# A change to a kernel

A Trainium2 kernel in Tile for eight cores. Each change is traced through the code before it is run; then its result is given, and at the end why.

## The inputs

From the reference program:

~~~python
kernel_name = 'mk_recurrent_d1_jaxref_r8_22ec8c'
~~~

The reference program's inputs, by name, type and shape, before any split over the cores:

~~~text
L0_attn_x: bfloat16 [4, 1024, 128]
L0_attn_Wqkv: bfloat16 [384, 128]
L0_attn_Wout: bfloat16 [128, 128]
L0_ffn_wqkv: bfloat16 [2, 128, 1536]
L0_ffn_q_scale: bfloat16 [2, 64]
L0_ffn_k_scale: bfloat16 [2, 64]
L0_ffn_wo: bfloat16 [2, 512, 128]
L0_ffn_ln_g: bfloat16 [2, 128]
L0_ffn_ln_b: bfloat16 [2, 128]
L0_ffn_w1: bfloat16 [2, 128, 682]
L0_ffn_b1: bfloat16 [2, 682]
L0_ffn_w2: bfloat16 [2, 341, 128]
L0_ffn_b2: bfloat16 [2, 128]
~~~

## The kernel

This version passes the check below.

~~~python
import contextlib
import numpy as np
import ml_dtypes
import concourse.bass as bass
from concourse import mybir
AF = mybir.ActivationFunctionType
ALU = mybir.AluOpType
BF = mybir.dt.bfloat16
H = mybir.dt.float16
F32 = mybir.dt.float32
I32 = mybir.dt.int32
TK = 640
HID = 341
B_START = 384
KC = ((0, 384), (384, 640))
QC = ((64, 384), (384, 640))
WINS = ((0, 1, 2, 3, 4), (5, 6, 7, 8))
TILES = ((0, 1, 2), (3, 4))
CH = (128, 128, 85)
def input_shard_spec():
    return {"L0_attn_x": (("core_a", "core_b"), None, None)}
def _tables():
    t = np.arange(TK, dtype=np.float64)
    half = np.arange(0, 64, 2, dtype=np.float64)
    ang = (1.0 / 10000.0 ** (half / 64.0))[:, None] * t[None, :]
    base = (half + 0.4 * 64) / (1.4 * 64)
    s = base[:, None] ** ((t - TK // 2) / 32.0)[None, :]
    rep = lambda m: np.tile(m, (4, 1))
    rot = np.stack([rep(np.cos(ang)), rep(np.sin(ang))], 1).astype(np.float16)
    stab = np.stack([rep(s), rep(1.0 / s)], 1).astype(np.float32)
    inv8 = 1.0 / 10000.0 ** (np.arange(0, 8, 2, dtype=np.float64) / 8.0)
    d = np.arange(128) % 8
    ang8 = inv8[d // 2][:, None] * t[None, :]
    sign = np.where(d % 2 == 0, -1.0, 1.0)[:, None]
    rope = np.stack([np.cos(ang8), np.sin(ang8) * sign], 1).astype(np.float16)
    NEG = -1.0e30
    r = np.arange(64)[:, None]
    c = np.arange(64)[None, :]
    band = np.concatenate([np.where(r >= c, 0.0, NEG), np.where(r <= c, 0.0, NEG)], 0)
    blk1 = np.where((r <= c) & (r // 32 == c // 32), 0.0, NEG)
    blk = np.concatenate([blk1, blk1], 0)
    eye = np.eye(128)
    sw = np.arange(128) ^ 1
    perm = np.zeros((128, 128))
    perm[np.arange(128), sw] = 1.0
    cen = eye - 1.0 / 128
    clo = cen.copy()
    clo[64:] = 0
    chi = cen.copy()
    chi[:64] = 0
    hot = np.zeros((128, 4))
    hot[np.arange(128), np.arange(128) // 32] = 1.0
    m4 = np.zeros((128, 4))
    m4[np.arange(128), (np.arange(128) % 32) // 8] = 1.0
    sel = np.zeros((128, 4, 128))
    for k in range(4):
        for h in range(4):
            sel[4 * k + h, k, 32 * h:32 * h + 32] = 1.0
    cb = np.concatenate([eye, band, blk, hot, m4, sel.reshape(128, 512)], 1).astype(ml_dtypes.bfloat16)
    ch = np.concatenate([eye, clo, chi, perm], 1).astype(np.float16)
    return rot, stab, rope, cb, ch
def kernel(tc, ins, outs):
    nc = tc.nc
    rot_np, stab_np, rope_np, cb_np, ch_np = _tables()
    rot_d = nc.inline_tensor(rot_np, name="rot_tab")
    stab_d = nc.inline_tensor(stab_np, name="stab_tab")
    rope_d = nc.inline_tensor(rope_np, name="rope_tab")
    cb_d = nc.inline_tensor(cb_np, name="cb_tab")
    ch_d = nc.inline_tensor(ch_np, name="ch_tab")
    V, S, G, P = nc.vector, nc.scalar, nc.gpsimd, nc.tensor
    SY = nc.sync
    with contextlib.ExitStack() as es:
        cst = es.enter_context(tc.sbuf_pool(name="cst", bufs=1))
        pools = [es.enter_context(tc.psum_pool(name=f"ps{i}", bufs=b)) for i, b in enumerate((4, 3, 1))]
        cache = {}
        def tl(name, shape, dt):
            if name not in cache:
                cache[name] = cst.tile(list(shape), dt, name=name)
            return cache[name]
        def bank(i, shape=(128, 512), dt=F32):
            return pools[i].tile(list(shape), dt, name=f"pb{i}")
        x = ins["L0_attn_x"]
        xab = tl("xab", [128, 2, 5, 128], BF)
        G.memset(xab[0:64, 0, 0, :], 0.0)
        SY.dma_start(out=xab[:, 1, :, :], in_=x[0, B_START:1024, :].rearrange("(j p) c -> p j c", p=128))
        S.dma_start(out=xab[:, 0, 1:5, :], in_=x[0, 64:576, :].rearrange("(j p) c -> p j c", p=128))
        SY.dma_start(out=xab[64:128, 0, 0, :], in_=x[0, 0:64, :])
        prow = tl("prow", [4, 64], BF)
        SY.dma_start(out=prow[0:2, :], in_=ins["L0_ffn_q_scale"][:, :])
        SY.dma_start(out=prow[2:4, :], in_=ins["L0_ffn_k_scale"][:, :])
        cb = tl("cb", [128, 776], BF)
        S.dma_start(out=cb[:], in_=cb_d[:, :])
        ident, band, blkm = cb[:, 0:128], cb[:, 128:192], cb[:, 192:256]
        hot, m4c = cb[:, 256:260], cb[:, 260:264]
        sel16 = cb[0:16, 264:776].rearrange("p (k d) -> p k d", k=4)
        ch = tl("ch", [128, 512], H)
        SY.dma_start(out=ch[:], in_=ch_d[:, :])
        identh, clo, chi, perm = (ch[:, 128 * i:128 * i + 128] for i in range(4))
        wst = tl("wst", [128, 2, 512], BF)
        wv = [tl(f"wv{l}", [128, 512], BF) for l in range(2)]
        SY.dma_start(out=wst[:].rearrange("p a b -> p (a b)"), in_=ins["L0_ffn_wqkv"][0, :, 0:1024])
        rot = tl("rot", [128, 2, TK], H)
        S.dma_start(out=rot[:], in_=rot_d[:, :, :])
        lrow = tl("lrow", [2, 3, 128], BF)
        for i, nm in enumerate(["L0_ffn_ln_g", "L0_ffn_ln_b", "L0_ffn_b2"]):
            SY.dma_start(out=lrow[:, i, :], in_=ins[nm][:, :])
        b1row = tl("b1row", [2, 682], BF)
        SY.dma_start(out=b1row[:], in_=ins["L0_ffn_b1"][:, :])
        S.dma_start(out=wv[0][:], in_=ins["L0_ffn_wqkv"][0, :, 1024:1536])
        stab = tl("stab", [128, 2, TK], F32)
        SY.dma_start(out=stab[:], in_=stab_d[:, :, :])
        wo, w1, w2 = [], [], []
        for l in range(2):
            wo.append(tl(f"wo{l}", [128, 4, 128], BF))
            w1.append(tl(f"w1{l}", [128, 682], BF))
            w2.append(tl(f"w2{l}", [128, 3, 128], BF))
        wa = tl("wa", [128, 4, 128], BF)
        rope = tl("rope", [128, 2, TK], H)
        def load_layer(l):
            SY.dma_start(out=wo[l][:], in_=ins["L0_ffn_wo"][l].rearrange("(c p) d -> p c d", p=128))
            SY.dma_start(out=w1[l][:], in_=ins["L0_ffn_w1"][l])
            SY.dma_start(out=w2[l][:, 0:2, :], in_=ins["L0_ffn_w2"][l, 0:256, :].rearrange("(c p) d -> p c d", p=128))
            SY.dma_start(out=w2[l][0:85, 2, :], in_=ins["L0_ffn_w2"][l, 256:341, :])
        load_layer(0)
        SY.dma_start(out=wa[:, 0:3, :], in_=ins["L0_attn_Wqkv"][:, :].rearrange("(c p) d -> p c d", p=128))
        SY.dma_start(out=wa[:, 3, :], in_=ins["L0_attn_Wout"][:, :])
        SY.dma_start(out=rope[:], in_=rope_d[:, :, :])
        SY.dma_start(out=wv[1][:], in_=ins["L0_ffn_wqkv"][1, :, 1024:1536])
        load_layer(1)
        hotone = tl("hotone", [128, 1], BF)
        V.memset(hotone[:], 1.0)
        fl2 = tl("fl2", [128, 2], F32)
        V.memset(fl2[:], 1.0)
        V.memset(fl2[0:64, 0:1], 0.0)
        vt, vs = {}, {}
        for l in range(2):
            for s in range(2):
                n = len(TILES[s])
                vt[l, s] = tl(f"vt{l}{s}", [128, n, 8, 65], H)
                vs[l, s] = tl(f"vs{l}{s}", [128, 2, 8, 65], H)
                G.memset(vt[l, s][:, :, :, 64:65], 1.0)
        G.memset(vt[1, 0][0:64, 0, :, :], 0.0)
        def rsqrt(out, v, n, tag, E=None):
            E = E or V
            sh = tl(f"rs_i{tag}", [128, n], I32)
            y = tl(f"rs_y{tag}", [128, n], F32)
            t = tl(f"rs_t{tag}", [128, n], F32)
            V.tensor_scalar(sh[:], v.bitcast(I32), 1, None, op0=ALU.logical_shift_right)
            V.tensor_scalar(y[:].bitcast(I32), sh[:], -1.0, float(0x5F3759DF), op0=ALU.mult, op1=ALU.add)
            if E is G:
                hv = tl(f"rs_h{tag}", [128, n], F32)
                V.tensor_scalar(hv[:], v, -0.5, None, op0=ALU.mult)
                for k in range(2):
                    G.tensor_tensor(t[:], y[:], y[:], op=ALU.mult)
                    G.tensor_tensor(t[:], t[:], hv[:], op=ALU.mult)
                    G.tensor_scalar(t[:], t[:], 1.5, None, op0=ALU.add)
                    G.tensor_tensor(out if k == 1 else y[:], t[:], y[:], op=ALU.mult)
                return
            for k in range(2):
                V.tensor_tensor(t[:], y[:], y[:], op=ALU.mult)
                V.scalar_tensor_tensor(t[:], t[:], -0.5, v, op0=ALU.mult, op1=ALU.mult)
                V.scalar_tensor_tensor(out if k == 1 else y[:], t[:], 1.5, y[:], op0=ALU.add, op1=ALU.mult)
        half = V.snap(V.partition_id() % 2)
        xt = tl("xt", [128, 5, 128], BF)
        V.tensor_copy(xt[:].unsqueeze(1), xab[:, bass.ds(half, 1), :, :])
        flag = tl("flag", [128, 1], F32)
        V.tensor_copy(flag[:], fl2[:, bass.ds(half, 1)])
        V.tensor_copy(vt[0, 0][:, 0, :, 64:65], flag[:].unsqueeze(1).broadcast_to([128, 8, 1]))
        hT, xT = {}, {}
        for l in range(2):
            for s in range(2):
                n = KC[s][1] - KC[s][0]
                hT[l, s] = tl(f"hT{l}{s}", [128, n + 1], H)
                xT[l, s] = tl(f"xT{l}{s}", [128, n], H)
        G.memset(hT[0, 0][64:128, 0:1], 0.0)
        for s in range(2):
            k0, k1 = KC[s]
            n, nt, j0 = k1 - k0, len(TILES[s]), TILES[s][0]
            st = tl(f"st{s}", [128, nt, 6], F32)
            mv = tl(f"mv{s}", [128, nt, 2], F32)
            for j in range(nt):
                V.bn_stats(st[:, j, :], xt[:, j0 + j, :])
            for j in range(nt):
                V.bn_aggr(mv[:, j, :], st[:, j, :])
            vv = tl(f"vv{s}", [128, nt], F32)
            V.tensor_scalar(vv[:], mv[:, :, 1], 1e-5, None, op0=ALU.add)
            rs0 = tl(f"lnr{s}", [128, nt], F32)
            rsqrt(rs0[:], vv[:], nt, f"ln{s}")
            if s == 0:
                V.tensor_tensor(rs0[:, 0:1], rs0[:, 0:1], flag[:], op=ALU.mult)
            xn = tl(f"xn{s}", [128, nt, 128], H)
            pt = bank(s, (128, n), H)
            for j in range(nt):
                V.tensor_scalar(xn[:, j, :], xt[:, j0 + j, :], mv[:, j, 0:1], rs0[:, j:j + 1], op0=ALU.subtract, op1=ALU.mult)
                P.transpose(pt[:, 128 * j:128 * j + 128], xn[:, j, :], identh)
            if s == 0:
                V.tensor_copy(hT[0, 0][64:128, 1:n + 1], pt[64:128, 0:n])
            else:
                V.tensor_copy(hT[0, 1][64:128, 1:n], pt[64:128, 0:n - 1])
                G.tensor_copy(hT[0, 1][64:128, 0:1], hT[0, 0][64:128, 384:385])
            S.copy(hT[0, s][0:64, 0:n], pt[0:64, 0:n])
            S.copy(xT[0, s][:], pt[:, 0:n])
        pc = bank(1)
        prx = tl("prx", [4, 2, 4, 32], BF)
        for hh in range(2):
            V.tensor_copy(prx[:, hh], prow[:, 32 * hh:32 * hh + 32].unsqueeze(1).broadcast_to([4, 4, 32]))
            P.matmul(pc[:, 4 * hh:4 * hh + 4], lhsT=prx[:, hh].rearrange("p a b -> p (a b)"), rhs=ident[0:4, 0:4], start=True, stop=True)
        for i in range(3):
            P.matmul(pc[:, 8 + 2 * i:10 + 2 * i], lhsT=lrow[:, i, :], rhs=ident[0:2, 0:2], start=True, stop=True)
        qsc = tl("qsc", [128, 14], F32)
        V.tensor_copy(qsc[:], pc[:, 0:14])
        qsn = tl("qsn", [128, 4], F32)
        V.tensor_scalar(qsn[:], pc[:, 4:8], -1.0, None, op0=ALU.mult)
        lnb = tl("lnb", [128, 2], BF)
        V.tensor_copy(lnb[:], pc[:, 10:12])
        rtab = {}
        def make_rtab(l):
            for kk in range(2):
                c0 = qsc[:, 2 * kk + l:2 * kk + l + 1]
                c1 = qsc[:, 4 + 2 * kk + l:5 + 2 * kk + l]
                c1n = qsn[:, 2 * kk + l:2 * kk + l + 1]
                r = tl(f"rtab{l}{kk}", [128, 2, 2, TK], H)
                rtab[l, kk] = r
                for i, (tb, cc) in enumerate([(0, c0), (0, c1), (1, c0), (1, c1n)]):
                    if l == 0 and kk == 0:
                        S.activation(r[:, i // 2, i % 2, :], rot[:, tb, :], AF.Copy, scale=cc)
                    else:
                        V.tensor_scalar(r[:, i // 2, i % 2, :], rot[:, tb, :], cc, None, op0=ALU.mult)
        wqk = []
        def prep_w(l):
            r = tl(f"wqk{l}", [128, 2, 2, 256], BF)
            for kk in (1, 0):
                for hh in range(2):
                    (V if l == 0 else G).tensor_copy(r[:, kk, hh, :].rearrange("p (h i) -> p h i", i=32),
                                  wst[:, kk, :].rearrange("p (h i) -> p h i", i=64)[:, :, 32 * hh:32 * hh + 32])
            wqk.append(r)
        w1g, b1c = [], []
        def prep_ffn(l):
            wg = tl(f"w1g{l}", [128, 682], H)
            G.tensor_scalar(wg[:], w1[l][:], qsc[:, 8 + l:9 + l], None, op0=ALU.mult)
            w1g.append(wg)
            pb = bank(1)
            for i in range(6):
                off = (i // 3) * HID + (i % 3) * 128
                m = CH[i % 3]
                P.matmul(pb[0:m, i:i + 1], lhsT=b1row[:, off:off + m], rhs=ident[0:2, l:l + 1], start=True, stop=False)
                P.matmul(pb[0:m, i:i + 1], lhsT=w1[l][:, off:off + m], rhs=lnb[:, l:l + 1], start=False, stop=True)
            bc = tl(f"b1c{l}", [128, 6], F32)
            for i in range(2):
                V.tensor_copy(bc[:, 3 * i:3 * i + 2], pb[:, 3 * i:3 * i + 2])
                V.tensor_copy(bc[0:85, 3 * i + 2:3 * i + 3], pb[0:85, 3 * i + 2:3 * i + 3])
            b1c.append(bc)
        b2r = tl("b2r", [2, 128], BF)
        sel1 = tl("sel1", [2, 128], BF)
        ro = {}
        xm = {}
        acts_e, acts_g = ([], []), ([], [])
        for l in range(2):
            for s in range(2):
                n = KC[s][1] - KC[s][0]
                ro[l, s, 1, 0] = tl(f"rk{l}{s}0", [128, 2, (384, 320)[s]], BF)
                ro[l, s, 1, 1] = tl(f"rk{l}{s}1", [128, 2, (384, 320)[s]], BF)
                ro[l, s, 0, 0] = tl(f"rq{s}0", [128, 2, n], BF)
                ro[l, s, 0, 1] = tl(f"rq{s}1", [128, 2, n], BF)
                xm[l, s] = tl(f"xm{l}{s}", [128, 1 + QC[s][1] - QC[s][0]], H)
        for g in range(2):
            G.memset(ro[1, 0, 1, g][:, :, 0:64], 0.0)
        for l in range(2):
            G.memset(xm[l, 0][:, 0:1], 0.0)
        def attention(l, s):
            k0, k1 = KC[s]
            q0, q1 = QC[s]
            nk, nq = k1 - k0, q1 - q0
            nt = len(TILES[s])
            h = hT[l, s]
            start = {0: q0 - k0, 1: (q0 - k0 if l else 0)}
            raw, sq, sm = {}, {}, {}
            order = [(1, 0), (0, 0), (1, 1), (0, 1)]
            for (kk, g) in order:
                a = start[kk]
                rw = tl(f"raw{s}{kk}{g}", [128, 2, nk], H)
                for hh in range(2):
                    ps = bank(s)
                    P.matmul(ps[:, a:nk], lhsT=wqk[l][:, kk, hh, 128 * g:128 * g + 128], rhs=h[:, a:nk], start=True, stop=True)
                    S.copy(rw[:, hh, a:nk], ps[:, a:nk])
                raw[kk, g] = rw
                q_ = tl(f"sq{s}{kk}{g}", [128, 2, nk], BF)
                if a:
                    G.memset(q_[:, :, 0:a], 1.0)
                V.tensor_tensor(q_[:, :, a:nk], rw[:, :, a:nk], rw[:, :, a:nk], op=ALU.mult)
                sq[kk, g] = q_
                yield
            pn = bank(s)
            for j in range(nt):
                for kk in range(2):
                    for g in range(2):
                        for hh in range(2):
                            c = 16 * j + 8 * kk + 4 * g
                            P.matmul(pn[:, c:c + 4], lhsT=sq[kk, g][:, hh, 128 * j:128 * j + 128], rhs=hot, start=hh == 0, stop=hh == 1)
            n2 = tl(f"n2{s}", [128, 16 * nt], F32)
            V.tensor_scalar(n2[:], pn[:, 0:16 * nt], 1e-24, None, op0=ALU.max)
            rn = tl(f"rn{s}", [128, 16 * nt], BF)
            rsqrt(rn[:], n2[:], 16 * nt, f"qk{s}", G)
            yield
            for j in range(nt):
                pv = bank(s)
                r0 = 64 if (l == 1 and s == 0 and j == 0) else 0
                P.matmul(pv[r0:128, :], lhsT=h[:, 128 * j + r0:128 * j + 128], rhs=wv[l][:], start=True, stop=True)
                S.copy(vt[l, s][r0:128, j, :, 0:64], pv[r0:128, :].rearrange("p (h d) -> p h d", h=8))
            if s == 0:
                SY.dma_start(out=vs[l, 0][0:64], in_=vt[l, 0][64:128, 0:2])
                SY.dma_start(out=vs[l, 0][64:128], in_=vt[l, 0][0:64, 1:3])
            else:
                SY.dma_start(out=vs[l, 1][0:64, 0], in_=vt[l, 0][64:128, 2])
                SY.dma_start(out=vs[l, 1][0:64, 1], in_=vt[l, 1][64:128, 0])
                SY.dma_start(out=vs[l, 1][64:128], in_=vt[l, 1][0:64])
            yield
            for (kk, g) in order:
                a = start[kk]
                A = tl(f"mA{s}{kk}{g}", [128, 2, nk], H)
                B = tl(f"mB{s}{g}", [128, 2, nk], H)
                C = A
                tab = rtab[l, kk]
                V.tensor_tensor(A[:, :, a:nk], raw[kk, g][:, :, a:nk], tab[:, 0, :, k0 + a:k1], op=ALU.mult)
                V.tensor_tensor(B[:, :, a:nk], raw[kk, g][:, :, a:nk], tab[:, 1, :, k0 + a:k1], op=ALU.mult)
                (G if g else V).tensor_tensor(C[:, :, a:nk], A[:, :, a:nk], B[:, ::-1, a:nk], op=ALU.add)
                sm[kk, g] = C
            prt = bank(s, (16, nk), BF)
            for j in range(nt):
                P.transpose(prt[:, 128 * j:128 * j + 128], rn[:, 16 * j:16 * j + 16], ident)
            rnT = tl(f"rnT{s}", [16, nk], BF)
            S.copy(rnT[:], prt[:])
            yield
            pe = {}
            kofs = 0 if s == 0 else 64
            nw = len(WINS[s])
            for g in range(2):
                for kk in (1, 0):
                    a = start[kk]
                    pr = bank(s)
                    P.matmul(pr[:, a:nk], lhsT=sel16[:, 2 * kk + g, :], rhs=rnT[:, a:nk], start=True, stop=True)
                    rs = tl(f"rs{s}{kk}", [128, nk], BF)
                    V.tensor_tensor(rs[:, a:nk], pr[:, a:nk], stab[:, kk, k0 + a:k1], op=ALU.mult)
                    of = kofs if kk else 0
                    V.tensor_tensor(ro[l, s, kk, g][:, :, of + a:of + nk], sm[kk, g][:, :, a:nk], rs[:, a:nk].unsqueeze(1).broadcast_to([128, 2, nk - a]), op=ALU.mult)
                if s == 1:
                    G.tensor_copy(ro[l, 1, 1, g][:, :, 0:64], ro[l, 0, 1, g][:, :, 320:384])
                yield
                n = 64 * nw
                for hs in ((0, 1, 2, 3),) if s == 0 else ((0, 1), (2, 3)):
                    pss = {i: bank(s) for i in hs}
                    for i in hs:
                        P.matmul(pss[i][:, 0:n], lhsT=ident, rhs=band.unsqueeze(1).broadcast_to([128, nw, 64]), start=True, stop=True)
                    for wi, w in enumerate(WINS[s]):
                        kc = 64 * w - (0 if s == 0 else 320)
                        qc = 64 * (w + 1) - k0
                        for hh in range(2):
                            for i in hs:
                                rr = slice(32 * i, 32 * i + 32)
                                P.matmul(pss[i][:, 64 * wi:64 * wi + 64], lhsT=ro[l, s, 1, g][rr, hh, kc:kc + 128], rhs=ro[l, s, 0, g][rr, hh, qc:qc + 64],
                                         start=False, stop=True, skip_group_check=True, tile_position=(32 * i, 0))
                    for i in hs:
                        e = tl(f"pe{s}{g}{i}", [128, n], BF)
                        acts_e[l].append(S.activation(e[:], pss[i][:, 0:n], AF.Exp, scale=8.0))
                        pe[g, i] = e
                yield
            yield "B"
            oT = tl(f"oT{s}", [128, 4, nq], H)
            def av(ji):
                j = TILES[s][ji]
                po = [bank(s) for _ in range(2)]
                lo = 64 if j == 0 else 0
                for g in range(2):
                    for i in range(4):
                        for half_ in ((1,) if j == 0 else (0, 1)):
                            w = 2 * j - 1 + half_
                            wi = w - WINS[s][0]
                            if half_:
                                v_ = vt[l, s][:, ji, 4 * g + i, :]
                            else:
                                v_ = vs[l, s][:, ji - 1 if s == 0 else ji, 4 * g + i, :]
                            P.matmul(po[g][64 * half_:64 * half_ + 64, 65 * i:65 * i + 65], lhsT=pe[g, i][:, 64 * wi:64 * wi + 64], rhs=v_, start=True, stop=True)
                rd = tl(f"rd{s}{ji}", [128, 2, 4, 1], F32)
                ot = tl(f"ot{s}{ji}", [128, 2, 4, 64], H)
                for g in range(2):
                    pov = po[g][lo:128, 0:260].rearrange("p (h d) -> p h d", h=4)
                    V.reciprocal(rd[lo:128, g], pov[:, :, 64:65])
                    V.tensor_tensor(ot[lo:128, g], pov[:, :, 0:64], rd[lo:128, g].broadcast_to([128 - lo, 4, 64]), op=ALU.mult)
                return ot, lo
            def back(ji, ot, lo):
                j = TILES[s][ji]
                m = 128 - lo
                ptr = bank(s, (128, 4, 128), H)
                for c in range(4):
                    P.transpose(ptr[:, c, 0:m], ot[lo:128, c // 2, 2 * (c % 2):2 * (c % 2) + 2, :].rearrange("p a b -> p (a b)"), identh[lo:128, lo:128])
                c0 = 128 * j + lo - q0
                S.copy(oT[:, :, c0:c0 + m], ptr[:, :, 0:m])
            prev = None
            for ji in range(nt):
                cur = av(ji)
                if prev is not None:
                    back(ji - 1, *prev)
                prev = cur
                yield
            back(nt - 1, *prev)
            pm = bank(s)
            for c in range(4):
                P.matmul(pm[:, 0:nq], lhsT=wo[l][:, c, :], rhs=oT[:, c, :], start=c == 0, stop=False)
            P.matmul(pm[:, 0:nq], lhsT=identh, rhs=xT[l, s][:, q0 - k0:nk], start=False, stop=True)
            V.tensor_copy(xm[l, s][:, 1:1 + nq], pm[:, 0:nq])
            if s == 0:
                V.tensor_copy(xm[l, 1][:, 0:1], pm[:, nq - 1:nq])
            yield
        def ffn(l, s):
            k0, k1 = KC[s]
            q0, q1 = QC[s]
            nq = q1 - q0
            nt = len(TILES[s])
            z = xm[l, s]
            pc_ = bank(s)
            P.matmul(pc_[:, 0:nq], lhsT=clo, rhs=z[:, 1:1 + nq], start=True, stop=False)
            P.matmul(pc_[:, 0:nq], lhsT=chi, rhs=z[:, 0:nq], start=False, stop=True)
            s2 = tl(f"s2{s}", [128, nq], BF)
            S.activation(s2[:], pc_[:, 0:nq], AF.Square)
            hc = tl(f"hc{s}", [128, nq], H)
            S.copy(hc[:], pc_[:, 0:nq])
            tiles = [(j, max(128 * j, q0), 128 * j + 128) for j in TILES[s]]
            pvv = bank(s)
            for ji, (j, a, b) in enumerate(tiles):
                P.matmul(pvv[128 - (b - a):128, ji:ji + 1], lhsT=s2[:, a - q0:b - q0], rhs=hotone[:], start=True, stop=True)
            va = tl(f"va{s}", [128, nt], F32)
            if s == 0:
                V.memset(va[0:64, 0:1], 1.0)
                V.tensor_scalar(va[64:128, 0:1], pvv[64:128, 0:1], 1.0 / 128, 1e-5, op0=ALU.mult, op1=ALU.add)
                V.tensor_scalar(va[:, 1:3], pvv[:, 1:3], 1.0 / 128, 1e-5, op0=ALU.mult, op1=ALU.add)
            else:
                V.tensor_scalar(va[:], pvv[:, 0:nt], 1.0 / 128, 1e-5, op0=ALU.mult, op1=ALU.add)
            rsd = tl(f"rsd{s}", [128, nt], H)
            rsqrt(rsd[:], va[:], nt, f"f{s}", G)
            yield
            prs = bank(s)
            for ji, (j, a, b) in enumerate(tiles):
                lo = 128 - (b - a)
                P.matmul(prs[:, a - q0:b - q0], lhsT=rsd[lo:128, ji:ji + 1].broadcast_to([b - a, 128]), rhs=identh[lo:128, lo:128], start=True, stop=True)
            hn = tl(f"hn{s}", [128, nq], H)
            V.tensor_tensor(hn[:], prs[:, 0:nq], hc[:], op=ALU.mult)
            yield
            acts = []
            for c in range(3):
                m = CH[c]
                pg, pa = bank(s), bank(s)
                P.matmul(pg[0:m, 0:nq], lhsT=w1g[l][:, HID + 128 * c:HID + 128 * c + m], rhs=hn[:], start=True, stop=True)
                P.matmul(pa[0:m, 0:nq], lhsT=w1g[l][:, 128 * c:128 * c + m], rhs=hn[:], start=True, stop=True)
                gl = tl(f"gl{s}{c % 2}", [128, nq], BF)
                acts_g[l].append(S.activation(gl[0:m], pg[0:m, 0:nq], AF.Gelu, bias=b1c[l][0:m, 3 + c:4 + c]))
                ac = tl(f"ac{s}{c}", [128, nq], BF)
                V.scalar_tensor_tensor(ac[0:m], pa[0:m, 0:nq], b1c[l][0:m, c:c + 1], gl[0:m], op0=ALU.add, op1=ALU.mult)
                acts.append(ac)
                yield
            if l == 0:
                px = bank(s)
                for c in range(3):
                    P.matmul(px[:, 0:nq], lhsT=w2[0][0:CH[c], c, :], rhs=acts[c][0:CH[c], :], start=c == 0, stop=False)
                P.matmul(px[:, 0:nq], lhsT=identh, rhs=z[:, 1:1 + nq], start=False, stop=True)
                b2c = qsc[:, 12:13]
                h1 = hT[1, s]
                o = q0 - k0
                if s == 0:
                    V.memset(h1[64:128, 64:65], 0.0)
                    V.tensor_scalar(hT[1, 1][64:128, 0:1], px[64:128, nq - 1:nq], b2c[64:128], None, op0=ALU.add)
                V.tensor_scalar(h1[64:128, o + 1:o + nq], px[64:128, 0:nq - 1], b2c[64:128], None, op0=ALU.add)
                S.activation(h1[0:64, o:o + nq], px[0:64, 0:nq], AF.Identity, bias=b2c[0:64])
                S.activation(xT[1, s][:, o:o + nq], px[:, 0:nq], AF.Identity, bias=b2c)
                yield
                return
            py = bank(s, (128, nt, 128))
            th = tl(f"th{s}", [128, nt, 128], BF)
            u = tl(f"u{s}", [128, nt, 128], BF)
            rs_ = res[s]
            for ji, (j, a, b) in enumerate(tiles):
                lo = 128 - (b - a)
                o = py[lo:128, ji, :]
                for c in range(3):
                    P.matmul(o, lhsT=acts[c][0:CH[c], a - q0:b - q0], rhs=w2[1][0:CH[c], c, :], start=c == 0, stop=False)
                P.matmul(o, lhsT=z[:, 1 + a - q0:1 + b - q0], rhs=ident, start=False, stop=False)
                P.matmul(o, lhsT=sel1[:, 0:b - a], rhs=b2r[:], start=False, stop=True)
            parts = [(slice(0, 128), slice(0, 2))] if s else [(slice(64, 128), slice(0, 1)), (slice(0, 128), slice(1, 3))]
            for pp, js in parts:
                jx = slice(TILES[s][0] + js.start, TILES[s][0] + js.stop)
                S.activation(th[pp, js, :], py[pp, js, :], AF.Tanh, scale=0.5)
                V.scalar_tensor_tensor(u[pp, js, :], th[pp, js, :], 1.0, py[pp, js, :], op0=ALU.add, op1=ALU.mult)
                V.tensor_tensor(u[pp, js, :], u[pp, js, :], shalf[s][pp, js, :], op=ALU.mult)
                V.tensor_tensor(rs_[pp, js, :], u[pp, js, :], xt[pp, jx, :], op=ALU.add)
            yield
        waT = tl("waT", [128, 4, 128], BF)
        waP = tl("waP", [128, 2, 128], BF)
        shalf = [tl(f"shalf{s}", [128, len(TILES[s]), 128], H) for s in range(2)]
        res = [tl(f"res{s}", [128, len(TILES[s]), 128], BF) for s in range(2)]
        G.memset(res[0][0:64, 0, :], 0.0)
        def branch_w():
            pw = bank(2)
            for c in range(4):
                P.matmul(pw[:, 128 * c:128 * c + 128], lhsT=wa[:, c, :], rhs=ident, start=True, stop=True)
            V.tensor_copy(waT[:], pw[:].rearrange("p (c d) -> p c d", c=4))
            pw2 = bank(2)
            for c in range(2):
                P.matmul(pw2[:, 128 * c:128 * c + 128], lhsT=wa[:, c, :], rhs=perm, start=True, stop=True)
            V.tensor_copy(waP[:], pw2[:, 0:256].rearrange("p (c d) -> p c d", c=2))
        def branch(s):
            k0, k1 = KC[s]
            q0, q1 = QC[s]
            nq = q1 - q0
            nt = len(TILES[s])
            xq = xT[0, s][:, q0 - k0:k1 - k0]
            br = []
            for c in range(2):
                ta = tl(f"bta{s}{c}", [128, 2, nq], H)
                for i in range(2):
                    pp = bank(2)
                    P.matmul(pp[:, 0:nq], lhsT=(waT, waP)[i][:, c, :], rhs=xq, start=True, stop=True)
                    V.tensor_tensor(ta[:, i, :], pp[:, 0:nq], rope[:, i, q0:q1], op=ALU.mult)
                rr_ = tl(f"brot{s}{c}", [128, nq], H)
                G.tensor_tensor(rr_[:], ta[:, 0, :], ta[:, 1, :], op=ALU.add)
                br.append(rr_)
                yield
            qx = tl(f"qx{s}", [128, 4, nq], H)
            for j in range(4):
                V.tensor_scalar(qx[:, j, :], br[0][:], m4f[:, j:j + 1], None, op0=ALU.mult)
            bv = tl(f"bv{s}", [128, nt, 16, 9], H)
            G.memset(bv[:, :, :, 8:9], 1.0)
            pvb = bank(2, (128, nt, 128))
            tiles = [(j, max(128 * j, q0), 128 * j + 128) for j in TILES[s]]
            for ji, (j, a, b) in enumerate(tiles):
                P.matmul(pvb[128 - (b - a):128, ji, :], lhsT=xT[0, s][:, a - k0:b - k0], rhs=waT[:, 2, :], start=True, stop=True)
            parts = [(slice(0, 128), slice(0, 2))] if s else [(slice(64, 128), slice(0, 1)), (slice(0, 128), slice(1, 3))]
            for pp, js in parts:
                S.copy(bv[pp, js, :, 0:8], pvb[pp, js, :].rearrange("p j (h d) -> p j h d", h=16))
            yield
            boT = tl(f"boT{s}", [128, nq], BF)
            for ji, (j, a, b) in enumerate(tiles):
                lo = 128 - (b - a)
                bp = tl(f"bp{ji % 2}", [128, 4, 4, 64], BF)
                for g in range(4):
                    ps = bank(2, (128, 4, 64))
                    P.matmul(ps[lo:128], lhsT=ident[lo:128, lo:128], rhs=blkm[lo:128].unsqueeze(1).broadcast_to([128 - lo, 4, 64]), start=True, stop=True)
                    for p_ in range(lo // 64, 2):
                        c0 = 128 * j + 64 * p_ - q0
                        P.matmul(ps[64 * p_:64 * p_ + 64], lhsT=br[1][32 * g:32 * g + 32, c0:c0 + 64], rhs=qx[32 * g:32 * g + 32, :, c0:c0 + 64], start=False, stop=True, skip_group_check=True, tile_position=(32 * g, 64 * p_))
                    acts_e[s].append(S.activation(bp[lo:128, g], ps[lo:128], AF.Exp, scale=float(8 ** -0.5)))
                yield
                bo = tl(f"bo{s}{ji}", [128, 128], H)
                for p_ in range(lo // 64, 2):
                    pp = slice(64 * p_, 64 * p_ + 64)
                    po = bank(2, (128, 16, 9))
                    for hd in range(16):
                        P.matmul(po[pp, hd, :], lhsT=bp[pp, hd // 4, hd % 4, :], rhs=bv[pp, ji, hd, :], start=True, stop=True)
                    rd = tl(f"brd{s}{ji}{p_}", [128, 16, 1], F32)
                    V.reciprocal(rd[pp], po[pp, :, 8:9])
                    V.tensor_tensor(bo[pp, :].rearrange("p (h d) -> p h d", h=16), po[pp, :, 0:8], rd[pp].broadcast_to([64, 16, 8]), op=ALU.mult)
                pbt = bank(2, (128, 128), H)
                P.transpose(pbt[:, lo:128], bo[lo:128, :], identh[lo:128, lo:128])
                S.copy(boT[:, a - q0:b - q0], pbt[:, lo:128])
                yield
            pso = bank(2, (128, nt, 128))
            for ji, (j, a, b) in enumerate(tiles):
                P.matmul(pso[128 - (b - a):128, ji, :], lhsT=boT[:, a - q0:b - q0], rhs=waT[:, 3, :], start=True, stop=True)
            for pp, js in parts:
                S.activation(shalf[s][pp, js, :], pso[pp, js, :], AF.Copy, scale=0.5)
            yield
        m4f = tl("m4f", [128, 4], F32)
        prep_w(0)
        make_rtab(0)
        V.tensor_copy(m4f[:], m4c)
        def until_b(g_):
            for y in g_:
                if y == "B":
                    return
                yield
        def chain(*gens):
            for g_ in gens:
                if callable(g_):
                    g_()
                else:
                    yield from g_
                yield
        def mix(*gens):
            live = list(gens)
            while live:
                for it in list(live):
                    for _ in range(it[1]):
                        try:
                            next(it[0])
                        except StopIteration:
                            live.remove(it)
                            break
        def late():
            SY.dma_start(out=wst[:].rearrange("p a b -> p (a b)"), in_=ins["L0_ffn_wqkv"][1, :, 0:1024])
            make_rtab(1)
            prep_w(1)
            prep_ffn(1)
            V.tensor_copy(b2r[:], lrow[:, 2, :])
            V.tensor_copy(sel1[:], ident[0:2, 1:2].broadcast_to([2, 128]))
        at = {(l, s): attention(l, s) for l in range(2) for s in range(2)}
        def go(*gens):
            for g_ in gens:
                for _ in g_:
                    pass
        go(until_b(at[0, 0]), until_b(at[0, 1]))
        prep_ffn(0)
        late()
        go(at[0, 0], ffn(0, 0), at[0, 1], ffn(0, 1))
        go(until_b(at[1, 0]), until_b(at[1, 1]))
        branch_w()
        go(branch(0))
        go(at[1, 0], ffn(1, 0), branch(1), at[1, 1], ffn(1, 1))
        nosync = mybir.DependencyInfo(mybir.DependencyClass.NoSync, mybir.DependencyReason.DATA)
        for first, second in ((acts_e[0], acts_g[0]), (acts_g[0], acts_e[1]), (acts_e[1], acts_g[1])):
            for i2 in second:
                for i1 in first:
                    tc.add_manual_dep(i2.ins, i1.ins.name, nosync, reason="table order")
        ev = [tl(f"every{s}", [128, 8, len(TILES[s]) * 128], BF) for s in range(2)]
        with tc.collective(replica_groups=[list(range(8))], shared_outs=[ev[0][:], ev[1][:]], sems=2) as cc:
            for s in range(2):
                cc.remote_dma_broadcast_einops(ev[s][:], res[s][:].rearrange("p j c -> p (j c)"), remote_sem=cc.sems[s], repeat="R p f -> S p R f")
            for s in range(2):
                cc.wait_inc(cc.sems[s], 16, acquire=[ev[s][:]])
        out = outs[0]
        for s in range(2):
            for b in range(4):
                eng = SY if b % 2 == 0 else S
                a_ = ev[s][:, 2 * b, :].rearrange("p (j c) -> p j c", c=128)
                b_ = ev[s][:, 2 * b + 1, :].rearrange("p (j c) -> p j c", c=128)
                if s == 0:
                    eng.dma_start(out=out[b, 0:64, :], in_=a_[64:128, 0, :])
                    eng.dma_start(out=out[b, 64:320, :].rearrange("(j p) c -> p j c", p=128), in_=a_[:, 1:3, :])
                    eng.dma_start(out=out[b, 576:640, :], in_=b_[64:128, 1, :])
                    eng.dma_start(out=out[b, 640:768, :], in_=b_[:, 2, :])
                else:
                    eng.dma_start(out=out[b, 320:576, :].rearrange("(j p) c -> p j c", p=128), in_=a_[:])
                    eng.dma_start(out=out[b, 768:1024, :].rearrange("(j p) c -> p j c", p=128), in_=b_[:])
~~~

## The check

Each version is built for the chip and then run in the instruction-level simulator with its race detector on. The run must end, and the outputs must be finite and agree with the reference within bounds. A version can fail by a data race, a semaphore race, a deadlock, NaN or inf, wrong values, a read of memory that it has not written, or a refusal by the build. The simulator fills memory that was never written with NaN and refuses most reads of bytes that still belong to an earlier tile. Tile gives a tile its slot at its first write; tiles of one tag take their slots in the order in which the code first writes them, while other ready work may be reordered; a deadlock over slots is found when the kernel is built.

## Change 1, to the kernel above

~~~diff
--- before.py
+++ after.py
@@ -148,18 +148,37 @@
             V.tensor_scalar(sh[:], v.bitcast(I32), 1, None, op0=ALU.logical_shift_right)
             V.tensor_scalar(y[:].bitcast(I32), sh[:], -1.0, float(0x5F3759DF), op0=ALU.mult, op1=ALU.add)
             if E is G:
-                hv = tl(f"rs_h{tag}", [128, n], F32)
-                V.tensor_scalar(hv[:], v, -0.5, None, op0=ALU.mult)
-                for k in range(2):
-                    G.tensor_tensor(t[:], y[:], y[:], op=ALU.mult)
-                    G.tensor_tensor(t[:], t[:], hv[:], op=ALU.mult)
-                    G.tensor_scalar(t[:], t[:], 1.5, None, op0=ALU.add)
-                    G.tensor_tensor(out if k == 1 else y[:], t[:], y[:], op=ALU.mult)
+                e = tl(f"rs_e{tag}", [128, n], F32)
+                G.tensor_tensor(t[:], y[:], y[:], op=ALU.mult)
+                G.tensor_tensor(e[:], t[:], v, op=ALU.mult)
+                G.tensor_scalar(t[:], e[:], 0.375, -1.25, op0=ALU.mult, op1=ALU.add)
+                G.tensor_tensor(t[:], t[:], e[:], op=ALU.mult)
+                G.tensor_scalar(t[:], t[:], 1.875, None, op0=ALU.add)
+                G.tensor_tensor(out, t[:], y[:], op=ALU.mult)
                 return
             for k in range(2):
                 V.tensor_tensor(t[:], y[:], y[:], op=ALU.mult)
                 V.scalar_tensor_tensor(t[:], t[:], -0.5, v, op0=ALU.mult, op1=ALU.mult)
                 V.scalar_tensor_tensor(out if k == 1 else y[:], t[:], 1.5, y[:], op0=ALU.add, op1=ALU.mult)
+        qsc = tl("qsc", [128, 8], F32)
+        qsn = tl("qsn", [128, 4], F32)
+        lnc = tl("lnc", [128, 6], F32)
+        lnb = tl("lnb", [128, 2], BF)
+        prx = tl("prx", [4, 2, 4, 32], BF)
+        def scale_columns():
+            pc = bank(1)
+            for hh in range(2):
+                V.tensor_copy(prx[:, hh], prow[:, 32 * hh:32 * hh + 32].unsqueeze(1).broadcast_to([4, 4, 32]))
+                P.matmul(pc[:, 4 * hh:4 * hh + 4], lhsT=prx[:, hh].rearrange("p a b -> p (a b)"), rhs=ident[0:4, 0:4], start=True, stop=True)
+            V.tensor_copy(qsc[:], pc[:, 0:8])
+            V.tensor_scalar(qsn[:], pc[:, 4:8], -1.0, None, op0=ALU.mult)
+        def ln_columns():
+            pc = bank(1)
+            for i in range(3):
+                P.matmul(pc[:, 2 * i:2 + 2 * i], lhsT=lrow[:, i, :], rhs=ident[0:2, 0:2], start=True, stop=True)
+            V.tensor_copy(lnc[:], pc[:, 0:6])
+            V.tensor_copy(lnb[:], pc[:, 2:4])
+        scale_columns()
         half = V.snap(V.partition_id() % 2)
         xt = tl("xt", [128, 5, 128], BF)
         V.tensor_copy(xt[:].unsqueeze(1), xab[:, bass.ds(half, 1), :, :])
@@ -200,19 +219,6 @@
                 G.tensor_copy(hT[0, 1][64:128, 0:1], hT[0, 0][64:128, 384:385])
             S.copy(hT[0, s][0:64, 0:n], pt[0:64, 0:n])
             S.copy(xT[0, s][:], pt[:, 0:n])
-        pc = bank(1)
-        prx = tl("prx", [4, 2, 4, 32], BF)
-        for hh in range(2):
-            V.tensor_copy(prx[:, hh], prow[:, 32 * hh:32 * hh + 32].unsqueeze(1).broadcast_to([4, 4, 32]))
-            P.matmul(pc[:, 4 * hh:4 * hh + 4], lhsT=prx[:, hh].rearrange("p a b -> p (a b)"), rhs=ident[0:4, 0:4], start=True, stop=True)
-        for i in range(3):
-            P.matmul(pc[:, 8 + 2 * i:10 + 2 * i], lhsT=lrow[:, i, :], rhs=ident[0:2, 0:2], start=True, stop=True)
-        qsc = tl("qsc", [128, 14], F32)
-        V.tensor_copy(qsc[:], pc[:, 0:14])
-        qsn = tl("qsn", [128, 4], F32)
-        V.tensor_scalar(qsn[:], pc[:, 4:8], -1.0, None, op0=ALU.mult)
-        lnb = tl("lnb", [128, 2], BF)
-        V.tensor_copy(lnb[:], pc[:, 10:12])
         rtab = {}
         def make_rtab(l):
             for kk in range(2):
@@ -222,10 +228,7 @@
                 r = tl(f"rtab{l}{kk}", [128, 2, 2, TK], H)
                 rtab[l, kk] = r
                 for i, (tb, cc) in enumerate([(0, c0), (0, c1), (1, c0), (1, c1n)]):
-                    if l == 0 and kk == 0:
-                        S.activation(r[:, i // 2, i % 2, :], rot[:, tb, :], AF.Copy, scale=cc)
-                    else:
-                        V.tensor_scalar(r[:, i // 2, i % 2, :], rot[:, tb, :], cc, None, op0=ALU.mult)
+                    V.tensor_scalar(r[:, i // 2, i % 2, :], rot[:, tb, :], cc, None, op0=ALU.mult)
         wqk = []
         def prep_w(l):
             r = tl(f"wqk{l}", [128, 2, 2, 256], BF)
@@ -237,7 +240,7 @@
         w1g, b1c = [], []
         def prep_ffn(l):
             wg = tl(f"w1g{l}", [128, 682], H)
-            G.tensor_scalar(wg[:], w1[l][:], qsc[:, 8 + l:9 + l], None, op0=ALU.mult)
+            G.tensor_scalar(wg[:], w1[l][:], lnc[:, l:l + 1], None, op0=ALU.mult)
             w1g.append(wg)
             pb = bank(1)
             for i in range(6):
@@ -462,7 +465,7 @@
                 for c in range(3):
                     P.matmul(px[:, 0:nq], lhsT=w2[0][0:CH[c], c, :], rhs=acts[c][0:CH[c], :], start=c == 0, stop=False)
                 P.matmul(px[:, 0:nq], lhsT=identh, rhs=z[:, 1:1 + nq], start=False, stop=True)
-                b2c = qsc[:, 12:13]
+                b2c = lnc[:, 4:5]
                 h1 = hT[1, s]
                 o = q0 - k0
                 if s == 0:
@@ -605,14 +608,16 @@
             for g_ in gens:
                 for _ in g_:
                     pass
-        go(until_b(at[0, 0]), until_b(at[0, 1]))
+        def tail(l, s):
+            return chain(at[l, s], ffn(l, s))
+        go(until_b(at[0, 0]))
+        ln_columns()
         prep_ffn(0)
+        go(tail(0, 0))
         late()
-        go(at[0, 0], ffn(0, 0), at[0, 1], ffn(0, 1))
-        go(until_b(at[1, 0]), until_b(at[1, 1]))
+        go(until_b(at[1, 0]), tail(1, 0))
         branch_w()
-        go(branch(0))
-        go(at[1, 0], ffn(1, 0), branch(1), at[1, 1], ffn(1, 1))
+        go(branch(0), until_b(at[0, 1]), tail(0, 1), until_b(at[1, 1]), branch(1), tail(1, 1))
         nosync = mybir.DependencyInfo(mybir.DependencyClass.NoSync, mybir.DependencyReason.DATA)
         for first, second in ((acts_e[0], acts_g[0]), (acts_g[0], acts_e[1]), (acts_e[1], acts_g[1])):
             for i2 in second:
~~~

### Trace

1. The hunks in order.
 - `rsqrt`, the `E is G` arm: two Newton steps become one third-order step; tile `rs_h{tag}` becomes `rs_e{tag}`, the same `[128, n]` F32.
 - New `scale_columns` and `ln_columns`: `qsc` shrinks from 14 to 8 columns, `lnc` `[128, 6]` is new, and each function takes one `bank(1)`. The old inline block is removed.
 - `make_rtab`: the ScalarE branch is dropped, so all four tables go to VectorE.
 - `prep_ffn`: `qsc[:, 8 + l]` becomes `lnc[:, l]`.
 - `ffn`: `b2c` becomes `lnc[:, 4:5]`.
 - Driver: new `tail`; the order of attention, ffn, branch and `late` calls is changed.

2. Does the new polynomial still give rsqrt? With e = v·y², the code forms (0.375e − 1.25)·e + 1.875 and multiplies by y. At e = 1 this is 1. The series of e^(−1/2) about 1 is 1 − d/2 + 3d²/8; expanding 0.375(1+d)² − 1.25(1+d) + 1.875 gives 1 − 0.5d + 0.375d². The two match. The shift seed is off by about 3.5 %, so d is about 0.07 and the remaining error is about 0.3125·d³, near 1e-4. Outputs `rn` (BF) and `rsd` (H) hide most of that. The values stand.

3. Are the operands legal on GpSimd? `v` is `n2[:]` or `va[:]`, both SBUF F32 tiles written by VectorE, the latter with rows 0:64 of column 0 set by `V.memset` for s = 0. The Trainium skill says GpSimd cannot touch PSUM, and no PSUM operand appears. `rs_e` is written by its second instruction before the third reads it.

4. Column numbers. Old `pc[:, 8:14]` held ln_g, ln_b, b2 as pairs by layer. New `pc[:, 2*i:2+2*i]` puts g at 0:2, b at 2:4, b2 at 4:6. `lnc[:, l]` is g of layer l; `lnb` copies 2:4; `lnc[:, 4:5]` is b2 of layer 0, formerly `qsc[:, 12:13]`. `make_rtab` uses `qsc` indices up to 2·1+1 = 3 and 4+3 = 7, inside 8 columns. Consistent.

5. Who writes `qsc`, `qsn`, `lnc`, `lnb` before the reads? `scale_columns()` is called straight after its definition, with `ident` and `prow` already loaded; `make_rtab(0)` follows much later. `ln_columns()` is called before `prep_ffn(0)`, and `prep_ffn(1)` sits in `late()`. Every one of these reads has its writer ahead of it.

6. The new driver order, with generators expanded:
 at00 to B, ln, prep_ffn(0), at00 rest, ffn(0,0), late, at10 to B, at10 rest, ffn(1,0), branch_w, branch(0), at01 to B, at01 rest, ffn(0,1), at11 to B, branch(1), at11 rest, ffn(1,1).
 `until_b` returns at "B" but `at` still holds the generator, so `chain` resumes it. Nothing is lost there.

7. Layer 1, half 0 inputs. `hT[1, 0]` and `xT[1, 0]` come from ffn(0,0) with o = 64: columns 65:384 plus the memset at 64 on partitions 64:128, and 64:384 on 0:64. `wqk[1]`, `rtab[1, kk]`, `w1g[1]`, `b1c[1]`, `b2r`, `sel1` come from `late()`, which precedes at10. `wst` is reloaded in `late()` after `prep_w(0)` has read it. For at01, `ro[0, 0, 1, g]` and `vt[0, 0]` carry the layer in their key, so at10 does not overwrite them. `xm[0, 1][:, 0:1]` is written by at00. These close.

8. Layer 1 ffn inputs from the branch. At l = 1, s = 0 the ffn ends with
 `V.tensor_tensor(u[pp, js, :], u[pp, js, :], shalf[s][pp, js, :], op=ALU.mult)`.
 Who has written `shalf[0]` by then? The only writer is in `branch(0)`: `S.activation(shalf[s][pp, js, :], pso[pp, js, :], AF.Copy, scale=0.5)`. There is no memset of `shalf`; only `res[0]` has one. Before the change, `go(branch(0))` ran ahead of `go(at[1, 0], ffn(1, 0), ...)`. Now `go(until_b(at[1, 0]), tail(1, 0))` emits the read, and `branch(0)` comes two lines later. On the first trip, `parts[0]` reads `shalf[0][64:128, 0:1, :]` with no earlier write at all; the second part reads `[0:128, 1:3, :]` likewise.

9. Can the scheduler move the write ahead? Tile derives edges from access history in emission order. The read finds no writer, so it gets no read-after-write edge; the later write gets a write-after-read edge on the read. That fixes the wrong order. The tile also has no slot, since the slot comes with the first write, which is the branch(0) activation. The read is of bytes never written.

10. Do the manual edges rescue it, since g1 waits on e1, e1 on g0, and g0 on e0 with branch(0)'s Exps? They put those Exps before ffn(1,0)'s Gelus, but not the `shalf` copy, which is held behind the read. They worsen it: `pso` holds the sole `pb2` slot until that copy; branch(1)'s banks need the slot; its Exps are in `acts_e[1]`, before ffn(1,0)'s Gelus, before the read. If the unwritten read were let through, the waits would form a ring: read, copy, slot, branch(1) Exp, Gelu, read.

11. The other half: ffn(1,1) reads `shalf[1]` after `branch(1)` in the same `go`, so its write is first. The backward edges by themselves existed already: branch(0)'s Exps in `acts_e[0]` followed ffn(0,0)'s Gelus in the old text too. at01 and branch(0) use `pb1` and `pb2`, while the waiting ffn(0,0) holds only `pb0`, so no ring arises there.

12. Weighing. The arithmetic, columns and column writers hold. The fault on every schedule is the moved read of `shalf[0]`, emitted before its only writer. The slot ring of step 10 rests on the same misplaced line and would show as a deadlock if nothing objects to the read itself first. The forecast is a failure as a read of memory never written, with deadlock as the nearest alternative.

Verdict before the run: it reads memory that it has not written, or goes out of bounds (chance of passing: 3 in 100).

### Result

The version deadlocked.

~~~text
concourse.bass_interp.DeadlockException: Deadlock detected!
Tile pb2_1890 (needed by I-1891, InstMatmult from kernel.py::523) is waiting for a slot of tag 'pb2' (without tag= or offset=, a tile's tag is its name) of pool 'ps2' (bufs=1); all of that tag's slots are held by pb2_1353.
Tile pb0_1109 (needed by I-1111, InstMatmult from kernel.py::455) is waiting for a slot of tag 'pb0' (without tag= or offset=, a tile's tag is its name) of pool 'ps0' (bufs=4); all of that tag's slots are held by pb0_1097, pb0_1098, pb0_1103, pb0_1104.
Tile pb1_2142 (needed by I-2144, InstMatmult from kernel.py::456) is waiting for a slot of tag 'pb1' (without tag= or offset=, a tile's tag is its name) of pool 'ps1' (bufs=3); all of that tag's slots are held by pb1_2135, pb1_2136, pb1_2141.
If the tiles on a line above must be live at the same time, raise bufs= for their tag or give some of them another tag.
Core 0, ins I-1101, InstActivation from kernel.py::458 deadlocked waiting for instruction I-1992, InstActivation from kernel.py::552 to start in instruction I-1101
Core 0, ins I-1101, InstActivation from kernel.py::458 deadlocked waiting for instruction I-1923, InstActivation from kernel.py::552 to start in instruction I-1101
Core 0, ins I-1102, InstTensorScalarPtr from kernel.py::460 deadlocked waiting for instruction I-1101, InstActivation from kernel.py::458 to complete in instruction I-1102
Core 0, ins I-1107, InstActivation from kernel.py::458 deadlocked 
~~~

## Trying a fix

Step 10 names this ring. pb2_1353 is branch(0)'s `pso`, the one pb2 slot; pb2_1890 is branch(1)'s `pp`; I-1101 is ffn(1,0)'s Gelu, waiting for branch(1)'s Exps I-1992 and I-1923. The pb0 and pb1 lines are Gelu banks queued behind it. Cure: emit branch(0) before tail(1,0).

~~~diff
--- before.py
+++ after.py
@@ -616,7 +616,7 @@
         go(tail(0, 0))
         late()
-        go(until_b(at[1, 0]), tail(1, 0))
+        go(until_b(at[1, 0]))
         branch_w()
-        go(branch(0), until_b(at[0, 1]), tail(0, 1), until_b(at[1, 1]), branch(1), tail(1, 1))
+        go(branch(0), tail(1, 0), until_b(at[0, 1]), tail(0, 1), until_b(at[1, 1]), branch(1), tail(1, 1))
         nosync = mybir.DependencyInfo(mybir.DependencyClass.NoSync, mybir.DependencyReason.DATA)
         for first, second in ((acts_e[0], acts_g[0]), (acts_g[0], acts_e[1]), (acts_e[1], acts_g[1])):
~~~

The `shalf[0]` copy now precedes its read, so `pso` frees the pb2 slot without waiting for a layer 1 Gelu. The waiting ffn(0,0) and ffn(1,0) hold only pb0; the Exps they need come from pb1 and pb2 work, which takes no pb0 slot. Half-keyed tiles keep their layer order. Remaining risk: a fault hidden by the deadlock, such as the shorter `rsqrt` costing accuracy, near 1e-4, which should fit. Chance of passing: 88 in 100.

The patched version passed the check.

The run confirms that emitting `branch(0)` before `tail(1, 0)` removes the deadlock and keeps values within bounds; the patched version was not run on a chip. This cures the fault, giving up only the change's placing of `tail(1, 0)` ahead of `branch(0)`. The forecast's "the Exps they need come from pb1 and pb2 work" is too wide: those of `at[0, 0]` and `at[1, 0]` use `pb0`, emitted before the Gelus.

## Why change 1 failed

Three things decide it: a slot stays held until its tile's last accessor is done; the edges that Tile derives from accesses follow emission order; and the manual table edges do not, since they make `ffn(1, 0)`'s Gelus wait for `branch(1)`'s Exps, which are emitted later. The held slot and that wait are in the message. The edge that holds back the copy into `shalf[0]` is read from the code, since the printed part of the message does not name it. The passing kernel had the same table edges and the same single `pb2` slot, but its line `go(branch(0))` stood before `ffn(1, 0)`, so the copy into `shalf[0]` had no earlier reader to wait for.

On a chip. The build stops while the instructions are being ordered, so no program exists and nothing reaches a chip.

The trace in hindsight. Step 8 found the misplaced reader, and step 10 traced the reported ring correctly. The false step is step 12, with the verdict drawn from it, which called the deadlock "the nearest alternative". It took the condition in step 10, "If the unwritten read were let through", as unlikely to hold, and so assumed, without a check, that something would refuse the unwritten read before the ring was met.

The stated check settles the order: a deadlock over slots is found when the kernel is built, while unwritten memory is filled with NaN in the simulator, which runs afterwards. Nothing printed shows the build refusing such a read, and step 9 itself gave it no edge to wait on. Given a closed ring, the answer was a deadlock.

The unwritten read is real in the printed order, but its effect was not run. The patched version does not have it, since `branch(0)` precedes `tail(1, 0)`. The arithmetic and column counts of steps 2 and 4 recount correctly.

To carry over. When a reordered driver puts a tile's reader before its only writer, follow the resulting write-after-read edge through manual dependencies and single-slot tags. If it closes a ring, rank that build-time deadlock ahead of the unwritten read that only the simulator would meet.
